# A change to a kernel

A Trainium2 kernel in raw Bass. Each change is traced through the code before it is run; then its result is given, and at the end why.

## The inputs

From the reference program:

~~~python
kernel_name = 'mk_xattn_ffn_d1_seqx_r4_f5fc03'
~~~

The reference program's inputs, by name, type and shape:

~~~text
x: float32 [8, 256, 512]
ctx_2048: float32 [8, 256, 512]
L0_xattn_Wi: float32 [1536, 16]
L0_xattn_bi: float32 [16]
L0_xattn_Wf: float32 [1536, 16]
L0_xattn_bf: float32 [16]
L0_xattn_ln_scale: float32 [512]
L0_ffn_gate_up_packed: int32 [2816, 64]
L0_ffn_gate_up_scales: float16 [4, 2816]
L0_ffn_down_packed: int32 [512, 176]
L0_ffn_down_scales: float16 [11, 512]
~~~

## The kernel

This version passes the check below. Parts that the changes do not touch are left out, as marked.

~~~python
from contextlib import ExitStack
import concourse.bass as bass
from concourse import mybir
F32 = mybir.dt.float32
F16 = mybir.dt.float16
I32 = mybir.dt.int32
ALU = mybir.AluOpType
ACT = mybir.ActivationFunctionType
AX = mybir.AxisListType
P = 128
B, S, E, NH = 8, 256, 512, 16
DH = E // NH
PAIRS = B // 2
TT = 2 * S // P
KT = E // P
HG = P // DH
I = 1408
FT = I // P
GU = 2 * FT
HALF = P // 2
GROW = GU * KT
MW = HALF // 2
QROW = GROW // 4
CHUNK = QROW * MW
OW = E // 4
BLKS = 2
UNITS = 2 * KT
PX = 1024.0
EPS_LN = 1e-5
EPS = 1e-6
FP4_SCALE = 16384.0
SIGN_MASK = 0x80008000 - (1 << 32)
MAGN_MASK = 0x0E000E00
VAR_MAX = 1e38
RSQRT_START = float(0x5F3759DF)
ROWS = DH + NH
GCOLS = 2 * DH
TDEEP = 4
SCORES_AT = tuple(2 * u + 1 for u in range(UNITS))
SCORES = {h: u for u, h in enumerate(SCORES_AT)}
EXPS = {h - 2: u for u, h in enumerate(SCORES_AT) if u}
MASKS = EXPS
VALUES = {h + 1: u for u, h in enumerate(SCORES_AT)}
READ_O = {h + 2: u for u, h in enumerate(SCORES_AT)}
ADD = {h + 2: u for u, h in enumerate(SCORES_AT)}
SQUARES = {SCORES_AT[-2] + 3: 0, SCORES_AT[-1] + 3: 1}
SPARE = 19
LATE = 2
UP_CHUNKS = 8
UP_FIRST = 3
UP_EARLY = 5
DOWN_CHUNKS = 4
WORDS_AT = {1 + 2 * i: UP_EARLY + i for i in range(UP_CHUNKS - UP_EARLY + DOWN_CHUNKS)}
CONVERT_AT = {2 * i + 2: i for i in range(UP_CHUNKS)}
class Chain:
    def __init__(self, eng, sem):
        self.eng, self.sem, self.per, self.n, self.base = eng, sem, None, 0, 0
    def start(self, p):
        if self.per is None and self.n:
            self.per = self.n
        self.base = 0 if self.per is None else p * self.per
        self.n = 0
    def inc(self, ins):
        ins.then_inc(self.sem, 1)
        self.n += 1
    def wait(self):
        self.eng.wait_ge(self.sem, self.base + self.n)
    def link(self, ins):
        self.inc(ins)
        self.wait()
def xattn_ffn(nc, x, ctx, ctxT, w_gates, b_gates, ln_scale, gu_bytes, gu_scales, dn_bytes, dn_scales, out):
# ... lines 72 to 75 left out
    negm_dram = nc.dram_tensor("negm_dram", (2 * NH, S), F32, kind="Internal").ap()
    es = ExitStack()
    with es:
        def sb(name, shape, dt=F32):
            return es.enter_context(nc.sbuf_tensor(name, shape, dt))
        def sem(name):
            return es.enter_context(nc.semaphore(name))
        ident = sb("ident", [P, P])
# ... lines 84 to 98 left out
        negm = sb("negm", [P, 4, HG, S])
        dmat = sb("dmat", [P, 2, 2, BLKS, HG // 2, P])
# ... lines 101 to 113 left out
        nm = sb("nm", [ROWS, S])
# ... lines 115 to 128 left out
        gu_words = ts[:].rearrange("p a b c -> p (a b c)").bitcast(I32)[:, 0:GROW * MW].rearrange(
            "p (o w) -> p o w", w=MW)
# ... lines 131 to 145 left out
        pf = es.enter_context(nc.psum_tensor("pf", [P, 4, 512], F32))
        pq = es.enter_context(nc.psum_tensor("pq", [P, 3, 512], F32))
        po = es.enter_context(nc.psum_tensor("po", [P, 512], F32))
        pm = pq[:, 2]
        def spare(q, h):
            if isinstance(q, int) and q == PAIRS - 1:
                return h % 2 == 1
            return h == 0 or h % 2 == 1 and h >= SPARE + (LATE if q == 0 else 0)
        def slot(q, h):
            return h - LATE if q == 0 else h
        def bank(q, h, g):
            if spare(q, h):
                return pq[:, g] if g < 3 else po[:]
            return pf[:, g]
        def bank_back(p):
            return pf[:, 3] if p == 1 else pm
        def bank_qk(p, u, half):
            return pf[:, 2 * half] if p == 0 and u % 2 else pq[:, 2 * half]
        def bank_y(p, n):
            return po[:] if n == 2 else pq[:, min(n, 2)]
        s_const = sem("s_const")
        s_ln = sem("s_ln")
        s_scales = sem("s_scales")
        s_up = sem("s_up")
        s_down = sem("s_down")
        s_dsc = sem("s_dsc")
        s_dnb = sem("s_dnb")
        s_x = sem("s_x")
        s_xg = sem("s_xg")
        s_ctx = sem("s_ctx")
# ... lines 176 to 178 left out
        s_negm = [sem(f"s_negm{i}") for i in range(4)]
# ... lines 180 to 198 left out
        v_ready = sem("v_ready")
        xT_done = sem("xT_done")
        xT_read = sem("xT_read")
        g_done = sem("g_done")
        absf_ready = sem("absf_ready")
        softp_ready = sem("softp_ready")
        nm_ready = sem("nm_ready")
        am_ready = sem("am_ready")
        back_done = sem("back_done")
        aT_ready = sem("aT_ready")
        floor_ready = sem("floor_ready")
        qk_half = sem("qk_half")
        qk_done = sem("qk_done")
        vw_ready = sem("vw_ready")
        st_done = sem("st_done")
# ... lines 214 to 245 left out
        def take_wait(eng):
            eng.sem_inc(waits_taken, 1)
        block = es.enter_context(nc.Block())
        @block.sync
        def _(sp):
            def load_ctx(p):
                if not (isinstance(p, int) and p == 0):
                    sp.wait_ge(st_done, UNITS * p)
                    take_wait(sp)
                    sp.wait_ge(v_ready, TT * p)
                sp.dma_start(ctx_sb[:], ctx_pairs[p]).then_inc(s_ctx, 16)
            def load_ctxT(p):
                if not (isinstance(p, int) and p == 0):
                    sp.wait_ge(qk_done, UNITS * p)
                for k in range(KT):
                    sp.dma_start(xT[:, KT + k].rearrange("q (b s) -> q b s", b=2), ctxT_pairs[p][:, k]
                                 ).then_inc(s_ctxT, 16)
            def load_xg(p, q):
                if p > 0:
                    sp.wait_ge(xT_done, KT * p)
                sp.dma_start(xg, x_pairs[p]).then_inc(s_xg, 16)
            def load_x(p):
                sp.dma_start(x_sb[:], x_pairs[p]).then_inc(s_x, 16)
# ... lines 269 to 276 left out
            def spread_negm(p):
                sp.wait_ge(nm_ready, p + 1)
                take_wait(sp)
                if not (isinstance(p, int) and p == 0):
                    sp.wait_ge(exp_done, 2 * UNITS * p)
                for b in range(2):
                    sp.dma_start(negm_dram[b * NH:(b + 1) * NH], nm[b * DH:b * DH + NH]).then_inc(s_nm, 16)
                sp.wait_ge(s_nm, 32 * p + 32)
                take_wait(sp)
                load_units(range(1))
                sp.wait_ge(back_done, p + 1)
                take_wait(sp)
                load_units(range(1, 4))
            def late_negm(p):
                for u in range(4, UNITS):
                    sp.wait_ge(exp_done, 2 * UNITS * p + 2 * u - 6)
                    load_units((u,))
            def load_units(units):
                for u in units:
                    hg, b = u // 2, u % 2
                    r = b * NH + hg * HG
                    sp.dma_start(negm[:, u % 4].rearrange("q h s -> q (h s)"),
                                 negm_dram[r:r + HG, :].rearrange("h s -> (h s)").partition_broadcast(P)
                                 ).then_inc(s_negm[u % 4], 16)
            def place_down():
                sp.wait_ge(gu_ready, UP_CHUNKS)
                sp.wait_ge(dn4_ready, DOWN_CHUNKS)
                sp.dma_start(dn_parts[:, :, 0], dn_fp4).then_inc(s_dnb, 16)
                sp.dma_start(dn_parts[:, :, 1], dn_scales.partition_broadcast(P)).then_inc(s_dsc, 16)
            def store(q, tiles):
                for tt in tiles:
                    sp.wait_ge(o_ready, TT * q + tt + 1)
                    sp.dma_start(out_pairs[q][:, tt], x_res[:, tt]).then_inc(s_out, 16)
                if tt == TT - 1:
                    sp.wait_ge(s_out, 16 * TT * q + 16 * TT)
                    take_wait(sp)
            def iteration(p, q, n):
                if q is not None:
                    keep_residual(q)
                if p is not None:
                    load_x(p)
                    late_negm(p)
                    if q is None:
                        load_xg(n, q)
                    if n is not None:
                        load_ctx(n)
                        load_ctxT(n)
                if n is not None and q is not None:
                    load_xg(n, q)
                if q is None:
                    place_down()
                if n is not None:
                    spread_negm(n)
                if q is not None:
                    store(q, range(TT))
            load_xg(0, None)
            sp.dma_start(w_gate[:], w_gates).then_inc(s_const, 16)
            sp.dma_start(bias_col[:], b_gates).then_inc(s_const, 16)
            load_ctxT(0)
            for half in range(2):
                sp.dma_start(gu_words[half * HALF:(half + 1) * HALF].rearrange("p o w -> p (o w)"), gu_bytes
                             ).then_inc(s_up, 16)
            sp.dma_start(sc_raw[:], gu_scales).then_inc(s_scales, 16)
            load_ctx(0)
            for half in range(2):
                sp.dma_start(dn_words[half * HALF:(half + 1) * HALF].rearrange("p o w -> p (o w)"), dn_bytes
                             ).then_inc(s_down, 16)
            sp.dma_start(ln_row[:], ln_scale.partition_broadcast(P)).then_inc(s_ln, 16)
            spread_negm(0)
            iteration(0, None, 1)
# ... lines 347 to 352 left out
        def _(pool):
            def setup():
                pool.memset(ident[:], 0.0).then_inc(const_ready, 1)
                pool.wait_ge(const_ready, 1)
                pool.affine_select(out=ident[:], in_=ident[:], compare_op=ALU.not_equal, fill=1.0, base=0,
                                   pattern=[[-1, P]], channel_multiplier=1).then_inc(const_ready, 1)
                pool.wait_ge(const_ready, 2)
                pool.memset(neghalf[:], -0.5).then_inc(const_ready, 1)
                pool.memset(v_sb[:, :, :, DH:DH + 1], 1.0).then_inc(const_ready, 1)
                pool.memset(own_rows[:], float(DH) ** -0.5).then_inc(const_ready, 1)
                pool.wait_ge(const_ready, 5)
                pool.affine_select(out=own_rows[:], in_=own_rows[:], compare_op=ALU.is_ge, fill=0.0, base=0,
                                   pattern=[[-DH, HG], [0, DH + 1]], channel_multiplier=1
                                   ).then_inc(const_ready, 1)
                pool.wait_ge(const_ready, 6)
                pool.affine_select(out=own_rows[:], in_=own_rows[:], compare_op=ALU.is_ge, fill=0.0,
                                   base=DH - 1, pattern=[[DH, HG], [0, DH + 1]], channel_multiplier=-1
                                   ).then_inc(const_ready, 1)
                pool.wait_ge(const_ready, 7)
            def rstd1(p):
                pool.wait_ge(var1_ready, p + 1)
                pool.tensor_tensor(rs[:, 0], vv[:, 0], neghalf[:, 0:TT], ALU.pow).then_inc(rstd1_ready, 1)
            def centre_v(p):
                pool.wait_ge(am_ready, 2 * p + 2)
                take_wait(pool)
                pool.wait_ge(vmean_ready, p + 1)
                pool.wait_ge(s_ctx, 16 * p + 16)
                if not (isinstance(p, int) and p == 0):
                    pool.wait_ge(pv_done, UNITS * p)
                for tt in range(TT):
                    m = vmean[:, 1, tt * NH:(tt + 1) * NH].unsqueeze(2).to_broadcast([P, NH, DH])
                    pool.tensor_tensor(v_sb[:, tt, :, 0:DH],
                                       ctx_sb[:, tt].rearrange("q (h d) -> q h d", d=DH), m, ALU.add
                                       ).then_inc(v_ready, 1)
            def mask(p, u):
                for half in range(2):
                    pool.wait_ge(exp_done, 2 * UNITS * p + 2 * u + 1 + half)
                    take_wait(pool)
                    d = dmat[:, u % 2, half].rearrange("q k h s -> q (k h) s")
                    pool.affine_select(out=d, in_=d, compare_op=ALU.is_ge, fill=0.0, base=0,
                                       pattern=[[0, HG], [1, P]], channel_multiplier=-1
                                       ).then_inc(mask_done, 1)
                hg, b = u // 2, u % 2
                if u == 0:
                    pool.wait_ge(v_ready, TT * p + TT)
                for half in range(2):
                    pool.wait_ge(mask_done, 2 * UNITS * p + 2 * u + 1 + half)
                    pool.tensor_tensor(vw[:, u % 2, 2 * half:2 * half + 2],
                                       v_sb[:, 2 * b, hg * HG + 2 * half:hg * HG + 2 * half + 2, :],
                                       dmat[:, u % 2, half, 0, :, P - 1:P].to_broadcast([P, 2, DH + 1]), ALU.mult
                                       ).then_inc(vw_ready, 1)
# ... lines 404 to 417 left out
            def norm2(p):
                pool.wait_ge(var2_ready, p + 1)
                pool.tensor_tensor(rs[:, 1], vv[:, 1], neghalf[:, 0:TT], ALU.pow).then_inc(rstd2_ready, 1)
            def sum_t(q, h):
                pool.wait_ge(t_ready, 4 * FT * q + 2 * h + 2)
                pool.wait_ge(acc_ready, 4 * FT * q + 2 * h + 2)
                acc = ffn[:, 4 + 2 * (h % 2) + h // 2 % 2]
                pool.tensor_tensor(acc, acc, ts[:, h % TDEEP, 1], ALU.add).then_inc(tsum_ready, 1)
            def gated(q, j):
                pool.wait_ge(tsum_ready, 2 * FT * q + 2 * j + 2)
                pool.wait_ge(gg_ready, FT * q + j + 1)
                pool.tensor_tensor(hT[:, j], ffn[:, 6 + j % 2], th[:, j % 2], ALU.mult
                                   ).then_inc(h_ready, 1)
            def down_scale(q, tt):
                pool.wait_ge(ss_ready, TT * q + tt + 1)
                c = slice(tt, tt + 1)
                pool.tensor_scalar(ms[:, c], ssq[:, c], 1.0 / E, EPS, ALU.mult, ALU.add).then_inc(ms_ready, 1)
                pool.wait_ge(ms_ready, TT * q + tt + 1)
                pool.tensor_tensor(yr[:, c], ms[:, c], neghalf[:, c], ALU.pow).then_inc(yr_ready, 1)
            def residual2(q, tt):
                pool.wait_ge(y_scaled, TT * q + tt + 1)
                pool.wait_ge(s_res, 16 * q + 16)
                pool.tensor_tensor(x_res[:, tt], x_res[:, tt], th[:, 1], ALU.add).then_inc(o_ready, 1)
            def iteration(p, q, n):
                for h in range(GU):
                    if h == 1 and q:
                        residual2(q - 1, TT - 1)
                    if q is not None:
                        sum_t(q, h)
                        if h % 2 == 1 and h > 1:
                            gated(q, h // 2 - 1)
                    if q == 0 and h == LATE:
                        mask(p, 0)
                    if p is not None and slot(q, h) in MASKS:
                        mask(p, MASKS[slot(q, h)])
                    if q is None and h == 14:
                        rstd1(n)
                if q is None:
                    by_ln_scale(p)
                    residual1(p)
                    norm2(p)
                    centre_v(n)
                    return
                gated(q, FT - 1)
                if n is not None:
                    rstd1(n)
                if p is not None:
                    by_ln_scale(p)
                down_scale(q, 0)
                if p is not None:
                    residual2(q, 0)
                down_scale(q, 1)
                if p is not None:
                    residual1(p)
                    residual2(q, 1)
                    norm2(p)
                down_scale(q, 2)
                if p is not None:
                    residual2(q, 2)
                if n is not None:
                    centre_v(n)
                    mask(n, 0)
                down_scale(q, 3)
            setup()
            rstd1(0)
            centre_v(0)
            mask(0, 0)
            iteration(0, None, 1)
            for p in range(1, PAIRS - 1):
                iteration(p, p - 1, p + 1)
            iteration(PAIRS - 1, PAIRS - 2, None)
            iteration(None, PAIRS - 1, None)
        @block.scalar
        def _(act):
            chain = Chain(act, act_g)
            def read_xT(p):
                for m in range(KT):
                    act.wait_ge(xT_done, KT * p + m + 1)
                    if m == 0 and not (isinstance(p, int) and p == 0):
                        act.wait_ge(qk_done, UNITS * p)
                        act.wait_ge(pv_done, UNITS * p)
                    act.activation(xT[:, m], pq[:, m % 2], ACT.Copy).then_inc(xT_read, 1)
            def norm1(p):
                act.wait_ge(nb_ready, p)
                for tt in range(TT):
                    last = act.activation(xg[:, tt], xg[:, tt], ACT.Identity, bias=nb[:, tt:tt + 1],
                                          scale=rs[:, 0, tt:tt + 1])
                last.then_inc(xn_ready, 1)
            def softplus(p):
                chain.start(p)
                act.wait_ge(absf_ready, p + 1)
                chain.link(act.activation(lf[:, 1], lf[:, 0], ACT.Exp, scale=-1.0))
                act.activation(lf[:, 2], lf[:, 1], ACT.Ln, bias=1.0).then_inc(softp_ready, 1)
            def floors(p):
                act.wait_ge(aT_ready, p + 1)
                if not (isinstance(p, int) and p == 0):
                    act.wait_ge(hvar_ready, p)
                act.activation(floor[:].rearrange("q b c h -> q c b h"),
                               bank_back(p)[:, 4 * DH:8 * DH].rearrange("q (c b h) -> q c b h", c=2, b=2)[:, :, :, 0:NH],
                               ACT.Exp).then_inc(floor_ready, 1)
                act.activation(decay[:], bank_back(p)[:, 8 * DH:10 * DH].rearrange("q (b h) -> q b h", b=2)[:, :, 0:NH], ACT.Exp
                               ).then_inc(floor_ready, 1)
            def exps(p, u, half):
                hg, b = u // 2, u % 2
                if half == 0:
                    act.wait_ge(s_negm[u % 4], 32 * p + 16 * (u // 4) + 16)
                    act.wait_ge(aT_ready, p + 1)
                    if u >= 2:
                        act.wait_ge(pv_done, UNITS * p + u - 1)
                    elif not (isinstance(p, int) and p == 0):
                        act.wait_ge(hvar_ready, p)
                for hh in range(HG // 2):
                    h = 2 * half + hh
                    bh = b * DH + hg * HG + h
                    for c in range(BLKS):
                        last = act.activation(dmat[:, u % 2, half, c, hh], negm[:, u % 4, h, c * P:(c + 1) * P],
                                              ACT.Exp, bias=aT[:, c, bh:bh + 1])
                last.then_inc(exp_done, 1)
            def read_o(p, u):
                hg, b = u // 2, u % 2
                act.wait_ge(pv_done, UNITS * p + u + 1)
                act.activation(tok[:, 2 * b:2 * b + 2, hg * HG:(hg + 1) * HG, :].rearrange(
                                   "q c h d -> q c (h d)"),
                               po[:, 0:2 * HG * (DH + 1)].rearrange("q (c n) -> q c n", c=2),
                               ACT.Copy).then_inc(o_read, 1)
# ... lines 543 to 577 left out
            def down_scaled(q, tt):
                act.wait_ge(yr_ready, TT * q + tt + 1)
                if tt > 0:
                    act.wait_ge(o_ready, TT * q + tt)
                act.activation(th[:, 1], pf[:, tt], ACT.Copy, scale=yr[:, tt:tt + 1]).then_inc(y_scaled, 1)
            def read_scales():
                act.wait_ge(s_scales, 16)
                raw = sc_raw[:].rearrange("q (g w o) -> q g w o", g=KT, w=2)
                scale = gu_scale[:].rearrange("q (g w o) -> q g w o", g=KT, w=2)
                for w, by in enumerate((1.0 / PX, 0.5 / PX)):
                    act.activation(scale[:, :, w], raw[:, :, w], ACT.Copy, scale=by).then_inc(sc_ready, 1)
            def convert(i):
                act.wait_ge(fp4_ready, i // 2 + 1)
                r = slice(i * QROW // 2, (i + 1) * QROW // 2)
                act.activation(gu_val[:].rearrange("q o g k -> q (o g) k")[:, r], gu_fp4[:, r], ACT.Copy,
                               scale=FP4_SCALE).then_inc(gu_ready, 1)
            def iteration(p, q, n):
                for h in range(GU):
                    if q is not None:
                        scale_t(q, h)
                        if q == 0 and h == 0:
                            floors(p)
                        if q == 0 and h == 1:
                            exps(p, 0, 0)
                            exps(p, 0, 1)
                    elif h in CONVERT_AT:
                        convert(CONVERT_AT[h])
                    if h == 0 and q:
                        down_scaled(q - 1, TT - 1)
                    if p is not None and slot(q, h) in READ_O:
                        read_o(p, READ_O[slot(q, h)])
                    if q is not None:
                        if h % 2 == 1 and h > 1:
                            tanh(q, h // 2 - 1)
                    if p is not None:
                        s = slot(q, h)
                        if s in EXPS:
                            exps(p, EXPS[s], 0)
                            if q is None:
                                exps(p, EXPS[s], 1)
                        if q is not None and s - 1 in EXPS:
                            exps(p, EXPS[s - 1], 1)
                        if s in SQUARES:
                            squares(p, SQUARES[s])
                if q is not None:
                    tanh(q, FT - 1)
                if n is not None:
                    norm1(n)
                if q is not None:
                    down_squares(q, 0)
                if p is not None and q is not None:
                    down_scaled(q, 0)
                if q is not None:
                    down_squares(q, 1)
                if n is not None:
                    read_xT(n)
                if p is not None and q is not None:
                    down_scaled(q, 1)
                if n is not None:
                    softplus(n)
                if q is not None:
                    down_squares(q, 2)
                if p is not None:
                    read_yT(p)
                if p is not None and q is not None:
                    down_scaled(q, 2)
                if n is not None and q is not None:
                    floors(n)
                    exps(n, 0, 0)
                    exps(n, 0, 1)
                if q is not None:
                    down_squares(q, 3)
            read_xT(0)
            read_scales()
            softplus(0)
            floors(0)
            exps(0, 0, 0)
            exps(0, 0, 1)
            iteration(0, None, 1)
            act.wait_ge(s_dnb, 16)
            for p in range(1, PAIRS - 1):
                iteration(p, p - 1, p + 1)
            iteration(PAIRS - 1, PAIRS - 2, None)
            iteration(None, PAIRS - 1, None)
        @block.tensor
        def _(pe):
            def turn_x(p):
                first = isinstance(p, int) and p <= 1
                pe.wait_ge(xn_ready, p + 1)
                if not (isinstance(p, int) and p == 0):
                    pe.wait_ge(prod_done, 2 * UNITS * p)
                    pe.wait_ge(later_ready, UNITS * p)
                if not first:
                    pe.wait_ge(t_ready, 4 * FT * (p - 1))
                for m in range(KT):
                    if m >= 2:
                        pe.wait_ge(xT_read, KT * p + m - 1)
                    for tt in range(TT):
                        last = pe.transpose(pq[:, m % 2, tt * P:(tt + 1) * P], xg[:, tt, m * P:(m + 1) * P],
                                            ident[:])
                    last.then_inc(xT_done, 1)
            def gate_sums(p):
                pe.wait_ge(xT_read, KT * (p + 1))
                pe.wait_ge(s_ctxT, 16 * KT * (p + 1))
                if isinstance(p, int) and p == 0:
                    pe.wait_ge(wg_ready, 1)
                elif not (isinstance(p, int) and p == 1):
                    pe.wait_ge(acc_ready, 4 * FT * (p - 1))
                for k in range(2 * KT):
                    for gate in range(2):
                        for b in range(2):
                            r = (2 * gate + b) * DH
                            last = pe.matmul(pm[r:r + DH, 0:S], w_gate[:, k, gate * DH:(gate + 1) * DH],
                                             xT[:, k, b * S:(b + 1) * S], start=(k == 0), stop=(k == 2 * KT - 1))
                last.then_inc(g_done, 1)
            def turn_back(p):
                pe.wait_ge(am_ready, 2 * p + 2)
                take_wait(pe)
                if p > 1:
                    pe.wait_ge(yl_ready, KT * p)
                for k in range(4):
                    pe.transpose(bank_back(p)[:, 2 * DH * k:2 * DH * k + ROWS], am[:, k // 2, k % 2 * P:(k % 2 + 1) * P],
                                 ident[0:ROWS, 0:ROWS])
                last = pe.transpose(bank_back(p)[:, 8 * DH:8 * DH + ROWS], lf[:, 0, P:S], ident[0:ROWS, 0:ROWS])
                last.then_inc(back_done, 1)
            def scores(p, q, u, hh):
                hg, b = u // 2, u % 2
                if u == 0 and hh == 0:
                    pe.wait_ge(floor_ready, 2 * p + 2)
                if hh == 0:
                    pe.wait_ge(xT_read, KT * p + hg + 1)
                    if p == 0:
                        if u > 1:
                            pe.wait_ge(prod_done, 2 * u - 2)
                    elif u > 0:
                        pe.wait_ge(prod_done, 2 * UNITS * p + 2 * u)
                    elif q is not None:
                        pe.wait_ge(t_ready, 4 * FT * q + 1)
                        pe.wait_ge(acc_ready, 4 * FT * q + 1)
                else:
                    pe.wait_ge(qk_half, UNITS * p + u + 1)
                for blk in range(BLKS):
                    t0 = b * S + blk * P
                    for half in range(2):
                        r = slice((2 * half + hh) * DH, (2 * half + hh + 1) * DH)
                        c = (blk * 2 + hh) * P
                        last = pe.matmul(bank_qk(p, u, half)[:, c:c + P], xT[r, KT + hg, t0:t0 + P],
                                         xT[r, hg, t0:t0 + P], start=True, stop=True)
                last.then_inc(qk_done if hh else qk_half, 1)
            def state_sums(p, q, u):
                hg, b = u // 2, u % 2
                pe.wait_ge(vw_ready, 2 * UNITS * p + 2 * u + 2)
                if u > 0:
                    pe.wait_ge(later_ready, UNITS * p + u)
                elif q is not None:
                    pe.wait_ge(t_ready, 4 * FT * q + 2)
                pe.matmul(pq[:, 1, 0:HG * (DH + 1)], ctx_sb[:, 2 * b, hg * P:(hg + 1) * P],
                          vw[:, u % 2].rearrange("q h d -> q (h d)"), start=True, stop=True
                          ).then_inc(st_done, 1)
            def values(p, q, u):
                hg, b = u // 2, u % 2
                if u == 0 and q is not None:
                    pe.wait_ge(acc_ready, 4 * FT * q + 2)
                if u == 0:
                    pe.wait_ge(v_ready, TT * p + TT)
                if u > 0:
                    pe.wait_ge(o_read, UNITS * p + u)
                elif not (isinstance(p, int) and p == 0):
                    pe.wait_ge(o_read, UNITS * p)
                for half in range(2):
                    pe.wait_ge(prod_done, 2 * UNITS * p + 2 * u + 1 + half)
                    for s in range(BLKS):
                        for hh in range(2):
                            h = 2 * half + hh
                            pe.matmul(po[:, (s * HG + h) * (DH + 1):(s * HG + h + 1) * (DH + 1)],
                                      dmat[:, u % 2, half, s, hh], v_sb[:, 2 * b + s, hg * HG + h],
                                      start=True, stop=True)
                pe.wait_ge(state_ready, UNITS * p + u + 1)
                pe.matmul(pq[:, 1, HG * (DH + 1):2 * HG * (DH + 1)], xT[:, hg, b * S + P:(b + 1) * S],
                          state[:, u % 2].rearrange("q h d -> q (h d)"), start=True, stop=True
                          ).then_inc(pv_done, 1)
# ... lines 759 to 774 left out
            def ffn_up(q, h):
# ... lines 776 to 789 left out
                for g in range(KT):
                    if q == 0 and h == 1 and g == 3:
                        pe.wait_ge(floor_ready, 4)
                    if spare(q, h) and (prev < 0 or not spare(q, prev)):
                        pass
# ... lines 795 to 801 left out
                    for part in range(2):
                        last = pe.matmul(bank(q, h, g), gu_val[:, h // 2 + h % 2 * FT, g], yT[:, part, g],
                                         start=(part == 0), stop=(part == 1))
                    last.then_inc(pu_done, 1)
            def down(q, tt, js):
                if tt == 0 and js[0] == 0:
# ... lines 808 to 813 left out
                    if tt == 0:
                        pe.wait_ge(h_ready, FT * q + j + 1)
                    last = pe.matmul(pf[:, tt], hT[:, j, tt * P:(tt + 1) * P], w_down[:, j],
                                     start=(j == 0), stop=(j == FT - 1))
                if js[-1] == FT - 1:
                    last.then_inc(dn_done, 1)
            def keep_busy(count):
                words = ident[:].bitcast(F16)
                for _ in range(count):
                    pe.matmul(pf[:, 3], words[:, 0:P], words.unsqueeze(1).to_broadcast([P, 2, 2 * P]),
                              start=True, stop=True)
            def iteration(p, q, n):
                for h in range(GU):
                    if q is not None:
                        ffn_up(q, h)
                    if p is not None:
                        s = slot(q, h)
                        if q is None and s in VALUES and VALUES[s] + 1 < UNITS:
                            scores(p, q, VALUES[s] + 1, 0)
                            keep_busy(6 if VALUES[s] == 0 else 3)
                        if s in VALUES:
                            values(p, q, VALUES[s])
                            if q is None and VALUES[s] + 1 < UNITS:
                                scores(p, q, VALUES[s] + 1, 1)
                                state_sums(p, q, VALUES[s] + 1)
                                keep_busy(6 if VALUES[s] == 0 else 3)
                        if s in SCORES and (q is not None or SCORES[s] == 0):
                            scores(p, q, SCORES[s], 0)
                            if q is None:
                                keep_busy(16)
                            state_sums(p, q, SCORES[s])
                            scores(p, q, SCORES[s], 1)
                if q is not None:
                    down(q, 0, range(FT))
                    down(q, 1, range(FT))
                if n is not None:
                    if q is None:
                        keep_busy(16)
                    turn_x(n)
                    gate_sums(n)
                    if q is None:
                        keep_busy(36)
                if q is not None:
                    down(q, 2, range(FT))
                if p is not None:
                    turn_y(p)
                if q is not None:
                    down(q, 3, range(FT - 3))
                if n is not None:
                    turn_back(n)
                if q is not None:
                    down(q, 3, range(FT - 3, FT))
            pe.wait_ge(const_ready, 2)
            turn_x(0)
            gate_sums(0)
            turn_back(0)
            iteration(0, None, 1)
            pe.wait_ge(gu_ready, 8)
            for p in range(1, PAIRS - 1):
                iteration(p, p - 1, p + 1)
            iteration(PAIRS - 1, PAIRS - 2, None)
            iteration(None, PAIRS - 1, None)
        @block.vector
        def _(dve):
            g1, g2, po_steps = Chain(dve, dve_g1), Chain(dve, dve_g2), Chain(dve, dve_p)
            def stats(chain, src, k, tt):
                chain.link(dve.bn_stats(bst[:, k, tt], src))
                take_wait(dve)
                chain.inc(dve.bn_aggr(mv[:, k, tt], bst[:, k, tt]))
            def norm1_sums(p, tiles=range(TT)):
                if tiles[0] == 0:
                    g1.start(p)
                    dve.wait_ge(s_xg, 16 * p + 16)
                for tt in tiles:
                    stats(g1, xg[:, tt], 0, tt)
                if tiles[-1] < TT - 1:
                    return
                g1.wait()
                dve.tensor_scalar(vv[:, 0], mv[:, 0, :, 1], EPS_LN, None, ALU.add).then_inc(var1_ready, 1)
            def shift1(p):
                dve.wait_ge(rstd1_ready, p + 1)
                dve.scalar_tensor_tensor(nb[:], mv[:, 0, :, 0], -1.0, rs[:, 0], ALU.mult, ALU.mult
                                         ).then_inc(nb_ready, 1)
            def norm1(p):
                dve.wait_ge(rstd1_ready, p + 1)
                for tt in range(TT):
                    last = dve.tensor_scalar(xg[:, tt], xg[:, tt], mv[:, 0, tt, 0:1], rs[:, 0, tt:tt + 1],
                                             ALU.subtract, ALU.mult)
                last.then_inc(xn_ready, 1)
            def v_means(p):
                dve.wait_ge(s_ctx, 16 * p + 16)
                g1.link(dve.tensor_reduce(vmean[:, 0], ctx_sb[:].rearrange("q t (h d) -> q (t h) d", d=DH),
                                       AX.X, ALU.add))
                dve.tensor_scalar(vmean[:, 1], vmean[:, 0], -1.0 / DH, None, ALU.mult).then_inc(vmean_ready, 1)
# ... lines 908 to 915 left out
            def input_rows(p):
                i = slice(2 * DH, 2 * DH + ROWS)
                g2.link(dve.tensor_scalar(gates[:, 0], pm[i, 0:S], bias_col[i], None, ALU.add))
            def scans(p):
                dve.wait_ge(softp_ready, p + 1)
                g2.link(dve.scalar_tensor_tensor(lf[:, 3], gates[:, 1], 0.0, lf[:, 2], ALU.min, ALU.subtract))
                g2.link(dve.tensor_tensor_scan(lf[:, 1], lf[:, 3], lf[:, 3], 0.0, ALU.add, ALU.min))
                ins = dve.tensor_tensor(am[:, 0], gates[:, 0], lf[:, 1], ALU.subtract)
                ins.then_inc(am_ready, 1)
                dve.wait_ge(am_ready, 2 * p + 1)
                g2.link(dve.tensor_tensor_scan(lf[:, 2], am[:, 0], am[:, 0], -3.0e38, ALU.max, ALU.max))
                if not (isinstance(p, int) and p == 0):
                    dve.wait_ge(s_nm, 32 * p)
                dve.tensor_scalar(nm[:], lf[:, 2], -1.0, None, ALU.mult).then_inc(nm_ready, 1)
                dve.wait_ge(nm_ready, p + 1)
                g2.link(dve.tensor_scalar(lf[:, 0, P:S], nm[:, P:S], nm[:, P - 1:P], None, ALU.subtract))
                dve.scalar_tensor_tensor(am[:, 1], lf[:, 2], -1.0, lf[:, 1], ALU.mult, ALU.subtract
                                         ).then_inc(am_ready, 1)
            def read_a(p):
                dve.wait_ge(back_done, p + 1)
                dve.tensor_copy(aT[:], bank_back(p)[:, 0:4 * DH].rearrange("q (c n) -> q c n", c=2)[:, :, 0:ROWS]
                                ).then_inc(aT_ready, 1)
# ... lines 938 to 946 left out
            def keep_state(p, u):
                dve.wait_ge(st_done, UNITS * p + u + 1)
                dve.tensor_tensor(state[:, u % 2], pq[:, 1, 0:HG * (DH + 1)].rearrange(
                    "q (h d) -> q h d", h=HG), own_rows[:], ALU.mult).then_inc(state_ready, 1)
            def later_part(p, u):
                hg, b = u // 2, u % 2
                dve.wait_ge(pv_done, UNITS * p + u + 1)
                if u == 0:
                    dve.wait_ge(floor_ready, 2 * p + 2)
                dve.tensor_tensor(later[:, u % 2], pq[:, 1, HG * (DH + 1):2 * HG * (DH + 1)].rearrange(
                                      "q (h d) -> q h d", h=HG),
                                  decay[:, b, hg * HG:(hg + 1) * HG].unsqueeze(2).to_broadcast(
                                      [P, HG, DH + 1]), ALU.mult).then_inc(later_ready, 1)
            def add_later(p, u):
                hg, b = u // 2, u % 2
                dve.wait_ge(o_read, UNITS * p + u + 1)
                dve.wait_ge(later_ready, UNITS * p + u + 1)
                o = tok[:, 2 * b + 1, hg * HG:(hg + 1) * HG, :]
                dve.tensor_tensor(o, o, later[:, u % 2], ALU.add).then_inc(o_whole, 1)
            def head_sums(p):
                po_steps.start(p)
                dve.wait_ge(osq_ready, 2 * p + 2)
                po_steps.inc(dve.tensor_reduce(hn[:, 0], osq, AX.X, ALU.add))
# ... lines 970 to 1034 left out
            def gate(q, j):
                dve.wait_ge(th_ready, FT * q + j + 1)
                dve.scalar_tensor_tensor(th[:, j % 2], th[:, j % 2], 1.0, ffn[:, 4 + j % 2],
                                         ALU.add, ALU.mult).then_inc(gg_ready, 1)
# ... lines 1039 to 1044 left out
            def step(ins):
                ins.then_inc(dve_w, 1)
                own[0] += 1
                dve.wait_ge(dve_w, own[0])
            def decode(words, dst, side):
                a, b = (bits[:, k * CHUNK:(k + 1) * CHUNK].rearrange("q (o w) -> q o w", w=MW) for k in range(2))
                step(dve.tensor_scalar(a, words, shifts[:, side:side + 1], None, ALU.logical_shift_left))
                step(dve.tensor_scalar(b, a, 3, MAGN_MASK, ALU.logical_shift_right, ALU.bitwise_and))
                step(dve.scalar_tensor_tensor(dst, a, SIGN_MASK, b, ALU.bitwise_and, ALU.bitwise_or))
            def gate_weights():
                dve.wait_ge(s_const, 16 * 2)
                dve.tensor_tensor(w_gate[:, KT:2 * KT], w_gate[:, KT:2 * KT], w_gate[:, 2 * KT:3 * KT],
                                  ALU.add).then_inc(wg_ready, 1)
            def decode_up(i):
                if i == 0:
                    dve.wait_ge(const_ready, 7)
                    dve.wait_ge(s_up, 32)
                r = slice(i // 2 * QROW, (i // 2 + 1) * QROW)
                decode(gu_words[:, r], gu_bits[:, r, i % 2], i % 2)
                if i % 2 == 1:
                    dve.sem_inc(fp4_ready, 1)
            def decode_down(i):
                if i == 0:
                    dve.wait_ge(s_down, 32)
# ... lines 1069 to 1077 left out
            def iteration(p, q, n):
                for h in range(GU):
# ... lines 1080 to 1091 left out
                        i = WORDS_AT[h]
                        decode_up(i) if i < UP_CHUNKS else decode_down(i - UP_CHUNKS)
                    if p is not None and s in VALUES:
                        later_part(p, VALUES[s])
                    if p is not None and s in ADD:
                        add_later(p, ADD[s])
                    if q is None and 11 <= h < 11 + TT:
                        norm1_sums(n, (h - 11,))
                    if q is None and h == 11 + TT:
                        shift1(n)
                if q is None:
                    head_sums(p)
                    head_scale(p)
                    norm2_sums(p)
                    gate_rows(n)
# ... lines 1107 to 1146 left out
                decode_up(i)
            gate_rows(0)
            input_rows(0)
            v_means(0)
            scans(0)
            read_a(0)
            for i in range(UP_FIRST, UP_EARLY):
                decode_up(i)
            iteration(0, None, 1)
            dve.wait_ge(sc_ready, 2)
            for p in range(1, PAIRS - 1):
                iteration(p, p - 1, p + 1)
            iteration(PAIRS - 1, PAIRS - 2, None)
            iteration(None, PAIRS - 1, None)
_INS = ["x", "ctx_2048", "ctx_T", "gate_weights", "gate_biases", "L0_xattn_ln_scale",
        "gate_up_bytes", "gate_up_scales", "down_bytes", "L0_ffn_down_scales"]
def kernel(**inputs):
# ... lines 1164 to 1183 left out
    for name in _INS:
        a = _np.ascontiguousarray(inputs[name])
        arrays[f"in_{name}"] = a
        args.append(nc.dram_tensor(f"in_{name}", a.shape, _mybir.dt.from_np(a.dtype), kind="ExternalInput").ap())
    args.append(nc.dram_tensor("out_0", (B, S, E), F32, kind="ExternalOutput").ap())
# ... lines 1189 to 1192 left out
~~~

## The check

Each version is built for the chip and then run in the instruction-level simulator with its race detector on. The run must end, and the outputs must be finite and agree with the reference within bounds. A version can fail by a data race, a semaphore race, a deadlock, NaN or inf, wrong values, a read of memory that it has not written, or a refusal by the build. The simulator fills memory that was never written with NaN and refuses most reads of bytes that still belong to an earlier tile.

## Change 1, to the kernel above

~~~diff
--- before.py
+++ after.py
@@ -47,8 +47,8 @@
 SPARE = 19
 LATE = 2
 UP_CHUNKS = 8
-UP_FIRST = 3
-UP_EARLY = 5
+UP_FIRST = 4
+UP_EARLY = 4
 DOWN_CHUNKS = 4
 WORDS_AT = {1 + 2 * i: UP_EARLY + i for i in range(UP_CHUNKS - UP_EARLY + DOWN_CHUNKS)}
 CONVERT_AT = {2 * i + 2: i for i in range(UP_CHUNKS)}
@@ -158,7 +158,7 @@
                 return pq[:, g] if g < 3 else po[:]
             return pf[:, g]
         def bank_back(p):
-            return pf[:, 3] if p == 1 else pm
+            return pf[:, 0] if p == 0 else pf[:, 3] if p == 1 else pm
         def bank_qk(p, u, half):
             return pf[:, 2 * half] if p == 0 and u % 2 else pq[:, 2 * half]
         def bank_y(p, n):
@@ -204,6 +204,7 @@
         softp_ready = sem("softp_ready")
         nm_ready = sem("nm_ready")
         am_ready = sem("am_ready")
+        bc_done = sem("bc_done")
         back_done = sem("back_done")
         aT_ready = sem("aT_ready")
         floor_ready = sem("floor_ready")
@@ -283,7 +284,8 @@
                     sp.dma_start(negm_dram[b * NH:(b + 1) * NH], nm[b * DH:b * DH + NH]).then_inc(s_nm, 16)
                 sp.wait_ge(s_nm, 32 * p + 32)
                 take_wait(sp)
-                load_units(range(1))
+                if not (isinstance(p, int) and p == 0):
+                    load_units(range(1))
                 sp.wait_ge(back_done, p + 1)
                 take_wait(sp)
                 load_units(range(1, 4))
@@ -316,8 +318,6 @@
                 if p is not None:
                     load_x(p)
                     late_negm(p)
-                    if q is None:
-                        load_xg(n, q)
                     if n is not None:
                         load_ctx(n)
                         load_ctxT(n)
@@ -329,15 +329,21 @@
                     spread_negm(n)
                 if q is not None:
                     store(q, range(TT))
+            def load_gu(part):
+                rows = slice(part * GROW // 2, (part + 1) * GROW // 2)
+                cols = slice(part * GROW * MW // 2, (part + 1) * GROW * MW // 2)
+                for half in range(2):
+                    sp.dma_start(gu_words[half * HALF:(half + 1) * HALF, rows].rearrange("p o w -> p (o w)"),
+                                 gu_bytes[:, cols]).then_inc(s_up, 16)
             load_xg(0, None)
             sp.dma_start(w_gate[:], w_gates).then_inc(s_const, 16)
             sp.dma_start(bias_col[:], b_gates).then_inc(s_const, 16)
+            load_gu(0)
             load_ctxT(0)
-            for half in range(2):
-                sp.dma_start(gu_words[half * HALF:(half + 1) * HALF].rearrange("p o w -> p (o w)"), gu_bytes
-                             ).then_inc(s_up, 16)
+            load_ctx(0)
+            load_gu(1)
+            load_xg(1, None)
             sp.dma_start(sc_raw[:], gu_scales).then_inc(s_scales, 16)
-            load_ctx(0)
             for half in range(2):
                 sp.dma_start(dn_words[half * HALF:(half + 1) * HALF].rearrange("p o w -> p (o w)"), dn_bytes
                              ).then_inc(s_down, 16)
@@ -372,14 +378,14 @@
             def rstd1(p):
                 pool.wait_ge(var1_ready, p + 1)
                 pool.tensor_tensor(rs[:, 0], vv[:, 0], neghalf[:, 0:TT], ALU.pow).then_inc(rstd1_ready, 1)
-            def centre_v(p):
+            def centre_v(p, tiles=range(TT)):
                 pool.wait_ge(am_ready, 2 * p + 2)
                 take_wait(pool)
                 pool.wait_ge(vmean_ready, p + 1)
                 pool.wait_ge(s_ctx, 16 * p + 16)
                 if not (isinstance(p, int) and p == 0):
                     pool.wait_ge(pv_done, UNITS * p)
-                for tt in range(TT):
+                for tt in tiles:
                     m = vmean[:, 1, tt * NH:(tt + 1) * NH].unsqueeze(2).to_broadcast([P, NH, DH])
                     pool.tensor_tensor(v_sb[:, tt, :, 0:DH],
                                        ctx_sb[:, tt].rearrange("q (h d) -> q h d", d=DH), m, ALU.add
@@ -393,7 +399,9 @@
                                        pattern=[[0, HG], [1, P]], channel_multiplier=-1
                                        ).then_inc(mask_done, 1)
                 hg, b = u // 2, u % 2
-                if u == 0:
+                if p == 0 and u < 2:
+                    pool.wait_ge(v_ready, 2 * u + 2)
+                elif u == 0:
                     pool.wait_ge(v_ready, TT * p + TT)
                 for half in range(2):
                     pool.wait_ge(mask_done, 2 * UNITS * p + 2 * u + 1 + half)
@@ -442,12 +450,12 @@
                 for h in range(GU):
                     if h == 1 and q:
                         residual2(q - 1, TT - 1)
+                    if q == 0 and h == LATE - 1:
+                        mask(p, 0)
                     if q is not None:
                         sum_t(q, h)
                         if h % 2 == 1 and h > 1:
                             gated(q, h // 2 - 1)
-                    if q == 0 and h == LATE:
-                        mask(p, 0)
                     if p is not None and slot(q, h) in MASKS:
                         mask(p, MASKS[slot(q, h)])
                     if q is None and h == 14:
@@ -480,8 +488,9 @@
                 down_scale(q, 3)
             setup()
             rstd1(0)
-            centre_v(0)
+            centre_v(0, range(2))
             mask(0, 0)
+            centre_v(0, range(2, TT))
             iteration(0, None, 1)
             for p in range(1, PAIRS - 1):
                 iteration(p, p - 1, p + 1)
@@ -519,8 +528,12 @@
                                ).then_inc(floor_ready, 1)
             def exps(p, u, half):
                 hg, b = u // 2, u % 2
+                if p == 0 and u == 0:
+                    act.wait_ge(bc_done, half + 1)
+                elif half == 0:
+                    spread = 2 * p + u // 4 + 1 - (u % 4 == 0)
+                    act.wait_ge(s_negm[u % 4], 16 * spread)
                 if half == 0:
-                    act.wait_ge(s_negm[u % 4], 32 * p + 16 * (u // 4) + 16)
                     act.wait_ge(aT_ready, p + 1)
                     if u >= 2:
                         act.wait_ge(pv_done, UNITS * p + u - 1)
@@ -529,8 +542,9 @@
                 for hh in range(HG // 2):
                     h = 2 * half + hh
                     bh = b * DH + hg * HG + h
+                    m = pf[:, 2 * half + 1, hh * S:(hh + 1) * S] if p == 0 and u == 0 else negm[:, u % 4, h]
                     for c in range(BLKS):
-                        last = act.activation(dmat[:, u % 2, half, c, hh], negm[:, u % 4, h, c * P:(c + 1) * P],
+                        last = act.activation(dmat[:, u % 2, half, c, hh], m[:, c * P:(c + 1) * P],
                                               ACT.Exp, bias=aT[:, c, bh:bh + 1])
                 last.then_inc(exp_done, 1)
             def read_o(p, u):
@@ -650,9 +664,9 @@
             read_xT(0)
             read_scales()
             softplus(0)
-            floors(0)
             exps(0, 0, 0)
             exps(0, 0, 1)
+            floors(0)
             iteration(0, None, 1)
             act.wait_ge(s_dnb, 16)
             for p in range(1, PAIRS - 1):
@@ -702,7 +716,9 @@
                 last.then_inc(back_done, 1)
             def scores(p, q, u, hh):
                 hg, b = u // 2, u % 2
-                if u == 0 and hh == 0:
+                if p == 0 and u == 1 and hh == 0:
+                    pe.wait_ge(floor_ready, 2)
+                if p > 0 and u == 0 and hh == 0:
                     pe.wait_ge(floor_ready, 2 * p + 2)
                 if hh == 0:
                     pe.wait_ge(xT_read, KT * p + hg + 1)
@@ -738,7 +754,9 @@
                 hg, b = u // 2, u % 2
                 if u == 0 and q is not None:
                     pe.wait_ge(acc_ready, 4 * FT * q + 2)
-                if u == 0:
+                if p == 0 and u < 2:
+                    pe.wait_ge(v_ready, 2 * u + 2)
+                elif u == 0:
                     pe.wait_ge(v_ready, TT * p + TT)
                 if u > 0:
                     pe.wait_ge(o_read, UNITS * p + u)
@@ -817,10 +835,18 @@
                                      start=(j == 0), stop=(j == FT - 1))
                 if js[-1] == FT - 1:
                     last.then_inc(dn_done, 1)
-            def keep_busy(count):
+            def spread_first(half):
+                if half == 0:
+                    pe.wait_ge(nm_ready, 1)
+                for hh in range(2):
+                    r = 2 * half + hh
+                    last = pe.matmul(pf[:, 2 * half + 1, hh * S:(hh + 1) * S],
+                                     ident[0:ROWS, r:r + 1].to_broadcast([ROWS, P]), nm[:], start=True, stop=True)
+                last.then_inc(bc_done, 1)
+            def keep_busy(count, dst=None):
                 words = ident[:].bitcast(F16)
                 for _ in range(count):
-                    pe.matmul(pf[:, 3], words[:, 0:P], words.unsqueeze(1).to_broadcast([P, 2, 2 * P]),
+                    pe.matmul(pf[:, 3] if dst is None else dst, words[:, 0:P], words.unsqueeze(1).to_broadcast([P, 2, 2 * P]),
                               start=True, stop=True)
             def iteration(p, q, n):
                 for h in range(GU):
@@ -830,7 +856,10 @@
                         s = slot(q, h)
                         if q is None and s in VALUES and VALUES[s] + 1 < UNITS:
                             scores(p, q, VALUES[s] + 1, 0)
-                            keep_busy(6 if VALUES[s] == 0 else 3)
+                            if VALUES[s] == 0:
+                                keep_busy(6, po[:])
+                            else:
+                                keep_busy(3)
                         if s in VALUES:
                             values(p, q, VALUES[s])
                             if q is None and VALUES[s] + 1 < UNITS:
@@ -840,7 +869,7 @@
                         if s in SCORES and (q is not None or SCORES[s] == 0):
                             scores(p, q, SCORES[s], 0)
                             if q is None:
-                                keep_busy(16)
+                                keep_busy(8, po[:])
                             state_sums(p, q, SCORES[s])
                             scores(p, q, SCORES[s], 1)
                 if q is not None:
@@ -866,7 +895,10 @@
             pe.wait_ge(const_ready, 2)
             turn_x(0)
             gate_sums(0)
+            keep_busy(24, po[:])
+            spread_first(0)
             turn_back(0)
+            spread_first(1)
             iteration(0, None, 1)
             pe.wait_ge(gu_ready, 8)
             for p in range(1, PAIRS - 1):
@@ -1059,6 +1091,8 @@
                 if i == 0:
                     dve.wait_ge(const_ready, 7)
                     dve.wait_ge(s_up, 32)
+                if i == UP_CHUNKS // 2:
+                    dve.wait_ge(s_up, 64)
                 r = slice(i // 2 * QROW, (i // 2 + 1) * QROW)
                 decode(gu_words[:, r], gu_bits[:, r, i % 2], i % 2)
                 if i % 2 == 1:
@@ -1095,9 +1129,7 @@
                         later_part(p, VALUES[s])
                     if p is not None and s in ADD:
                         add_later(p, ADD[s])
-                    if q is None and 11 <= h < 11 + TT:
-                        norm1_sums(n, (h - 11,))
-                    if q is None and h == 11 + TT:
+                    if q is None and h == 15:
                         shift1(n)
                 if q is None:
                     head_sums(p)
@@ -1150,8 +1182,7 @@
             v_means(0)
             scans(0)
             read_a(0)
-            for i in range(UP_FIRST, UP_EARLY):
-                decode_up(i)
+            norm1_sums(1)
             iteration(0, None, 1)
             dve.wait_ge(sc_ready, 2)
             for p in range(1, PAIRS - 1):
~~~

### Trace

1. The hunks, in order.
 - `UP_FIRST` 3→4 and `UP_EARLY` 5→4; `WORDS_AT` follows.
 - `bank_back(0)` becomes `pf[:, 0]` (was `pm`, i.e. `pq[:, 2]`).
 - New semaphore `bc_done`.
 - `spread_negm(0)` no longer loads unit 0.
 - `load_xg(1)` leaves the first iteration for the prologue.
 - `load_gu(part)`: `gu_words` now arrives in four DMAs on `s_up`.
 - `centre_v` takes tiles; `mask` and `values` for p=0, u<2 wait for part of `v_ready`.
 - `mask(1, 0)` moves ahead of `sum_t(0, 1)`.
 - `exps`: unit 0 of p=0 reads `pf[:, 1]` and `pf[:, 3]`; the `s_negm` counts change; `floors(0)` follows those exps.
 - `scores`: the p=0 floor wait moves to u=1.
 - PE gains `spread_first`; `keep_busy` gets a destination.
 - `decode_up` adds a wait for 64; `norm1_sums(1)` precedes iteration 0; `shift1` stays at h=15.

2. Decode schedule. `WORDS_AT` is `{1+2*i: 4+i}` for i in 0..7, so h=1,3,5,7 decode up chunks 4..7 and h=9..15 the down chunks 0..3. `convert(4)` at h=10 needs `fp4_ready` 3, given by `decode_up(5)` at h=3. GROW is 22*4=88, QROW 22. Chunks 0..3 read rows 0..43, which is `load_gu(0)`; chunks 4..7 read rows 44..87, which is `load_gu(1)`. The columns split at 44*32=1408. The row ranges match.

3. Is `s_up` sound? The sync queue issues `load_gu(0)` (two DMAs, +16 each), then `load_ctxT(0)`, `load_ctx(0)`, `load_gu(1)` (two more, +16 each). `load_ctxT(0)` and `load_ctx(0)` skip their waits for p=0, and `load_gu` has none. The first wait on this queue after them is in `load_xg(1, None)`: `sp.wait_ge(xT_done, KT * p)`, which comes after all four. So all four can be in flight on one semaphore.

4. The reader: `decode_up(0)` does `dve.wait_ge(s_up, 32)` and reads rows 0..21 on all 128 partitions. Final count is 64. The value 32 can be made of, for example, 16 from the first DMA, 8 from the second and 8 from the third or fourth. The Trainium skill's DMA page says that up to 16 engines finish independently, that an intermediate value does not tell which bytes have landed, and that two DMAs in flight sharing one semaphore can let the earlier wait pass early. Issue order on the same queue does not mend it: the same page says completion is not FIFO per issuing engine.

5. Does another line order `load_gu(1)` behind the 32? `const_ready` 7 comes from Pool's setup alone and says nothing about these DMAs. `decode_up(0)` sits in the vector prologue, whose opening is left out, but a DVE wait there cannot delay the sync queue before `load_gu(1)`: that stretch of sync is printed and holds no wait. A DVE wait on something that transitively needs the first load would serve, but no printed DMA waits for `s_up`. Before the change the two DMAs summed to exactly 32, so the wait meant both. The suspicion stands: different increments can meet this wait. The later wait for 64 is a full count and is sound.

6. `s_xg`: `load_xg(1)` waits for `xT_done` 4. PE raises that after `xn_ready` 1, which follows DVE's `wait_ge(s_xg, 16)`. The first DMA is therefore complete before the second starts; that wait and the one for 32 are sound. Overwriting `xg` is covered too, since PE's transposes have read it. What `xg` aliases is left out.

7. Deadlock through that wait? `sc_raw`, the down words and `ln_row` queue behind `xT_done` 4. That needs ACT's `read_xT(0)`, which precedes `read_scales`. No cycle. `norm1_sums(1)` on DVE needs `s_xg` 32, also free of later DVE work.

8. `s_negm`: `spread = 2*p + u//4 + 1 - (u%4 == 0)`. Slot 0 is first loaded for unit 4 of p=0: 0+1+1-1=1, wait 16. p=1, u=0 gives 2, wait 32; p=1, u=4 gives 3, wait 48. Slot 1: p=0, u=1 gives 16; u=5 gives 32. Counts agree with loads. Unit 4 is loaded after `exp_done` 2, and later loads of each slot follow its earlier exps, so the increments do not mix.

9. `spread_first`: the stationary operand is a one-hot column of `ident` broadcast to [48,128], the moving one `nm` [48,256], output 256 fp32 columns. Two outputs fill one 2 KiB bank. Row r=2*half+hh is unit 0's head h. `nm` is fully written, and `nm_ready` 1 is awaited. The second start flag clears bits, not data, by the PSUM page of the Trainium skill, so head 0 survives. ACT waits `bc_done` half+1 before reading; PE is by then in another bank.

10. Bank `pf[:, 0]`: turn_back writes it, DVE reads it to `aT`, ACT's `floors` waits `aT_ready`. The next PE write is `scores` u=1, behind `floor_ready` 2. Closed. `pm`: `scores` u=0 writes `pq[:, 2]` without the floor wait, but PE passed `nm_ready` 1 and `am_ready` 2, which DVE gives after `input_rows` and its waited link; `gate_rows` precedes it on that queue. Its inner lines are left out.

11. `pf[:, 3]`: the early fillers now go to `po[:]`, unread until `values`. The default filler after `values(0)` follows `prod_done` 2; `products` is left out, but its input is the exps' output in `dmat`, so the bank was read by then.

12. `v_ready`: u=0 uses v tiles 0 and 1 with wait 2; u=1 uses 2 and 3 with wait 4. Pool runs `mask(0, 0)` between the two halves of `centre_v`, needing only `exp_done` 2, which ACT gives from `bc_done`, `aT` and `softplus`. No cycle. `mask(1, 0)` before `sum_t(0, 1)` needs ACT's exps after `scale_t(0, 1)`; its body is left out, but `sum_t(0, 0)` has already run and `TDEEP` is 4.

13. Weighing. Steps 6 to 12 found no fault in the printed lines. Step 4's wait is met by a mixture of increments on every schedule that lets all four DMAs be outstanding, and no printed line forbids that. It is also the first changed wait to run, before any PSUM change. The unordered read of `gu_words` is the consequence of the ambiguous wait, so the forecast is a semaphore race at `s_up` 32. The remaining doubt is whether the detector treats the queue's DMAs as ordered.

Verdict before the run: it fails with a semaphore race (chance of passing: 20 in 100).

### Result

The version failed with a semaphore race.

~~~text
SemaphoreRace: DVE (I-5103) waits for semaphore $103 s_up >= 32, which can be met by SP (I-55) (incremented it to 16), SP (I-56) (incremented it to 32) and also by SP (I-62) (incremented it to 48), SP (I-63) (incremented it to 64): on hardware the wait may pass after either.
~~~

## Trying a fix

Step 4 found it: DVE's `s_up >= 32` is meant for `load_gu(0)` (I-55, I-56), yet `load_gu(1)` (I-62, I-63) also feeds `s_up` while in flight. The second pair needs its own semaphore; an added sync wait would delay its issue, which the change wants early.

~~~diff
--- before.py
+++ after.py
@@ -168,4 +168,5 @@
         s_scales = sem("s_scales")
         s_up = sem("s_up")
+        s_up_late = sem("s_up_late")
         s_down = sem("s_down")
         s_dsc = sem("s_dsc")
@@ -335,5 +336,5 @@
                 for half in range(2):
                     sp.dma_start(gu_words[half * HALF:(half + 1) * HALF, rows].rearrange("p o w -> p (o w)"),
-                                 gu_bytes[:, cols]).then_inc(s_up, 16)
+                                 gu_bytes[:, cols]).then_inc(s_up_late if part else s_up, 16)
             load_xg(0, None)
             sp.dma_start(w_gate[:], w_gates).then_inc(s_const, 16)
@@ -1093,5 +1094,5 @@
                     dve.wait_ge(s_up, 32)
                 if i == UP_CHUNKS // 2:
-                    dve.wait_ge(s_up, 64)
+                    dve.wait_ge(s_up_late, 32)
                 r = slice(i // 2 * QROW, (i // 2 + 1) * QROW)
                 decode(gu_words[:, r], gu_bits[:, r, i % 2], i % 2)
~~~

Each semaphore now receives exactly two DMAs of 16, and each wait for 32 takes the full total, so no other increment can meet it. `decode_up(4)` waits before rows 44 to 87 are read. One more semaphore is used. The chief doubt is a second fault hidden by the first: what `xg` aliases is left out, and `load_xg(1)` now runs much earlier. The other waits and PSUM banks count out correctly. Chance of passing: 80 in 100.

The patched version passed the check.

The pass confirms that the `s_up` race is gone and that no second fault showed in the simulator; the patched version was not run on a chip. The patch cures the fault: each wait for 32 is now a full count on its own semaphore. It costs one semaphore and gives up no overlap and no part of the change. The forecast's remark that the other waits and PSUM banks count out rested partly on left-out lines.

## Why change 1 failed

The deciding rule comes from the message, and the Trainium skill's DMA page supports it: a DMA's engines finish independently, so two DMAs in flight on one semaphore can let an earlier wait pass early. Before the change only two DMAs fed `s_up`, so its 32 was the full count.

By that page a chip could be harmed as well: part of rows 0 to 43 of `gu_words` could be decoded before it lands, giving wrong weights. That harm was not run.

The trace in hindsight. The forecast before the first run was right, and steps 3 to 5 decided it. Step 13 says too much in "is met by a mixture of increments on every schedule": with all four DMAs outstanding the wait can be met by a mixture, but the first two may also finish first. Step 3's "The first wait on this queue after them is in `load_xg(1, None)`" holds.

Steps 10 and 11 rested partly on left-out lines (`gate_rows`, `products`), and step 12 on the left-out `scale_t`.

The result settles step 13's doubt whether the detector treats the queue's DMAs as ordered: it does not take the completion increments of these DMAs as ordered. That the patched version passed settles, for the simulator, the open PSUM, `v_ready` and `mask(1, 0)` points and what `xg` aliases, all of which the patch leaves alone.

To carry over. When one load is split into several DMAs on the same semaphore and a reader waits for a partial total, check whether anything orders the later DMAs' increments after that wait or after the increments that it counts; if not, give the parts separate semaphores, make the later DMAs wait, or have the reader wait for the full total.
